# A change to a kernel

A Trainium2 kernel in Tile for eight cores. Each change is traced through the code before it is run; then its result is given, and at the end why.

## The reference

~~~python
import numpy as np
import jax
import jax.numpy as jnp
def _softmax(x, axis=-1):
    return jax.nn.softmax(x, axis=axis)
def _gelu(x):
    return jax.nn.gelu(x, approximate=True)
def _silu(x):
    return jax.nn.silu(x)
def _sigmoid(x):
    return jax.nn.sigmoid(x)
def _layernorm(x, axis=-1, eps=1e-05):
    m = jnp.mean(x, axis=axis, keepdims=True)
    v = jnp.var(x, axis=axis, keepdims=True)
    return (x - m) / jnp.sqrt(v + eps)
def _scatter_add(tgt, idx, src, axis=0):
    return tgt.at[idx].add(src)
def _segment_sum(src, seg, n):
    return jax.ops.segment_sum(src, seg, n)
kernel_name = 'mk_adj_resnorm_d1_adj_r2_b3974e'
def setup_float32(seed: int=0):
    np.random.seed(seed)
    _w = jnp.asarray
    def _rec_inputs():
        import jax
        import jax.numpy as jnp
        _gk = jax.random.key(0)
        x = -0.0002928 + 1 * jax.random.normal(jax.random.fold_in(_gk, 1), (2048, 512), jnp.float32)
        _w = (1.0 + jnp.arange(2048, dtype=jnp.float32)) ** (-0.5)
        _w = _w / _w.mean()
        _pij = jnp.clip(0.00195312 * _w[:, None] * _w[None, :], 0.0, 1.0)
        _a = jax.random.uniform(jax.random.fold_in(_gk, 2), (2048, 2048)) < _pij
        _af = _a.astype(jnp.float32)
        adj = _af
        return (x, adj)
    x, adj = _rec_inputs()
    def _L0_gnn_setup():
        import jax, jax.numpy as jnp
        import numpy as np
        N = 2048
        D_IN = 512
        H = 16
        DH = D_IN // H
        ALPHA = 0.2
        MASK_VAL = -65500.0
        key = jax.random.key(0)
        ks = jax.random.split(key, 7)
        x = jax.random.normal(ks[0], (N, D_IN), dtype=jnp.float32)
        adj = jax.random.randint(ks[1], (N, N), 0, 2).astype(jnp.float32)
        s = 1.0 / np.sqrt(D_IN)
        W_seq = jax.random.normal(ks[2], (D_IN, D_IN), dtype=jnp.float32) * s
        a1 = jax.random.normal(ks[3], (DH,), dtype=jnp.float32) / np.sqrt(DH)
        a2 = jax.random.normal(ks[4], (DH,), dtype=jnp.float32) / np.sqrt(DH)
        W_out = jax.random.normal(ks[5], (D_IN, D_IN), dtype=jnp.float32) * s
        b_out = jax.random.normal(ks[6], (D_IN,), dtype=jnp.float32) * 0.01
        return {'x': x, 'adj': adj, 'W_seq': W_seq, 'a1': a1, 'a2': a2, 'W_out': W_out, 'b_out': b_out}
    _L0_gnn_all = _L0_gnn_setup()
    _L0_gnn_in = {k: v for k, v in _L0_gnn_all.items() if k in ('W_seq', 'a1', 'a2', 'W_out', 'b_out')}
    del _L0_gnn_all
    return {'x': x, 'adj': adj, 'L0_gnn_W_seq': _L0_gnn_in['W_seq'], 'L0_gnn_a1': _L0_gnn_in['a1'], 'L0_gnn_a2': _L0_gnn_in['a2'], 'L0_gnn_W_out': _L0_gnn_in['W_out'], 'L0_gnn_b_out': _L0_gnn_in['b_out']}
def reference_float32(x, adj, L0_gnn_W_seq, L0_gnn_a1, L0_gnn_a2, L0_gnn_W_out, L0_gnn_b_out):
    import jax
    import jax.numpy as jnp
    def _L0_gnn_ref(x, adj, W_seq, a1, a2, W_out, b_out):
        import jax, jax.numpy as jnp
        import numpy as np
        N = 2048
        D_IN = 512
        H = 16
        DH = D_IN // H
        ALPHA = 0.2
        MASK_VAL = -65500.0
        seq = (x @ W_seq).reshape(N, H, DH)
        score1 = jnp.einsum('nhd,d->hn', seq, a1)
        score2 = jnp.einsum('nhd,d->hn', seq, a2)
        scores = score1[:, :, None] + score2[:, None, :]
        scores = jax.nn.leaky_relu(scores, negative_slope=ALPHA)
        scores = scores + (1.0 - adj)[None, :, :] * MASK_VAL
        attn = jax.nn.softmax(scores, axis=-1)
        hidden = jnp.einsum('hij,jhd->ihd', attn, seq).reshape(N, D_IN)
        hidden = hidden @ W_out + b_out
        return jax.nn.elu(hidden)
    x = _layernorm(x + _L0_gnn_ref(x, adj, L0_gnn_W_seq, L0_gnn_a1, L0_gnn_a2, L0_gnn_W_out, L0_gnn_b_out), axis=-1)
    return x
_drawn_inputs = setup_float32
def setup_float32(seed=0):
    import zlib
    import numpy as np
    out = dict(_drawn_inputs(seed))
    spreads = {}
    factors = {'L0_gnn_b_out': 7.183}
    for name, (base, spread) in spreads.items():
        noise = np.random.default_rng([zlib.crc32(name.encode()), seed]).standard_normal(out[name].shape)
        drawn = base * np.exp(spread * noise) if base else spread * noise
        out[name] = jnp.asarray(drawn.astype(out[name].dtype))
    for name, factor in factors.items():
        out[name] = (out[name] * factor).astype(out[name].dtype)
    return out
def setup_inputs():
    return {k: jnp.asarray(v).astype(jnp.bfloat16) for k, v in setup_float32(0).items()}
def reference(**inputs):
    out = reference_float32(**{k: v.astype(jnp.float32) for k, v in inputs.items()})
    return jax.tree.map(lambda v: v.astype(jnp.bfloat16), out)
~~~

## The kernel

This version passes the check below.

~~~python
import contextlib
import concourse.bass as bass
import concourse.tile as tile
from concourse import mybir
from concourse.libnrt import PhysicalAddress, get_dma_mask_from_physical, logical_to_physical_core_id
from concourse.masks import make_identity
A = mybir.AluOpType
ACT = mybir.ActivationFunctionType
AX = mybir.AxisListType
ET = mybir.EngineType
BF = mybir.dt.bfloat16
F32 = mybir.dt.float32
G8 = [list(range(8))]
NJ = 16
NI = 16
W33 = 33
BANKS = ((0, 6), (6, 11), (11, 16))
NACT = (0, 0, 2, 0, 2, 0, 2, 2, 0, 2, 2, 0, 2, 2, 0, 0)
SAFE = 20.0
HALVES = (0, 1, 2, 3, 5)
def bank(it):
    b = 0 if it < 6 else 1 if it < 11 else 2
    return b, it - BANKS[b][0]
def input_shard_spec():
    return {"L0_gnn_W_seq": (None, ("core_a", "core_b", "hbm"))}
def exact_attention(tc, xT, w, waf, wa, ident, adj, hid):
    nc = tc.nc
    with (
        tc.sbuf_pool(name="xone", bufs=1) as op,
        tc.sbuf_pool(name="xrow", bufs=2) as rp,
        tc.psum_pool(name="xps", bufs=2) as ps,
    ):
        lo = op.tile([128, 4, 4], BF, name="lo")
        for q in range(2):
            nc.vector.tensor_tensor(out=lo[:, :, q * 2:q * 2 + 2], in0=waf[:, q].rearrange("p (k h) -> p k h", h=2),
                                    in1=wa[:, :, q * 2:q * 2 + 2], op=A.subtract)
        parts = [(v, k) for v in (wa, lo) for k in range(4)]
        zero = op.tile([128, 128], BF, name="zero")
        nc.vector.memset(zero[:], 0.0)
        V = op.tile([128, NJ, 64], BF, name="V")
        s2 = op.tile([128, 2, 2048], F32, name="s2")
        s1 = op.tile([128, NI, 2], F32, name="s1")
        with tc.For_i(0, NJ, 1) as c:
            rows = bass.ds(c * 128, 128)
            pv = ps.tile([128, 512], F32, name="a")
            for k in range(4):
                nc.tensor.matmul(pv[:, 0:64], xT[:, k, rows], w[:, k, :], start=(k == 0), stop=(k == 3))
            nc.vector.tensor_copy(out=V[:, bass.ds(c, 1), :].rearrange("p c d -> p (c d)"), in_=pv[:, 0:64])
            sc = ps.tile([128, 512], F32, name="b")
            for n, (v, k) in enumerate(parts):
                nc.tensor.matmul(sc[:, 0:2], xT[:, k, rows], v[:, k, 0:2], start=(n == 0), stop=(n == 7))
            nc.vector.tensor_copy(out=s1[:, bass.ds(c, 1), :].rearrange("p c h -> p (c h)"), in_=sc[:, 0:2])
        for h in range(2):
            with tc.For_i(0, 2048, 512) as q:
                cols = bass.ds(q, 512)
                sc = ps.tile([128, 512], F32, name="a")
                for n, (v, k) in enumerate(parts):
                    nc.tensor.matmul(sc[:], v[:, k, 2 + h:3 + h].to_broadcast([128, 128]), xT[:, k, cols],
                                     start=(n == 0), stop=(n == 7))
                nc.vector.tensor_copy(out=s2[:, h, cols], in_=sc[:])
        with tc.For_i(0, NI, 1) as it, tc.For_i(0, 2, 1) as h:
            arow = rp.tile([128, 2048], BF, name="arow")
            nc.sync.dma_start(out=arow[:], in_=adj[bass.ds(it * 128, 128), :])
            z = rp.tile([128, 2048], F32, name="z")
            m = rp.tile([128, 4], F32, name="m")
            nc.vector.tensor_copy(out=m[:, 3:4], in_=s1[:, bass.ds(it, 1), bass.ds(h, 1)].rearrange("p c h -> p (c h)"))
            nc.vector.tensor_scalar(out=z[:], in0=s2[:, bass.ds(h, 1), :].rearrange("p h i -> p (h i)"),
                                    scalar1=m[:, 3:4], scalar2=None, op0=A.add)
            nc.vector.scalar_tensor_tensor(out=z[:], in0=z[:], scalar=0.2, in1=z[:], op0=A.mult, op1=A.max)
            nb = rp.tile([128, 2048], F32, name="nb")
            nc.vector.tensor_scalar(out=nb[:], in0=arow[:], scalar1=-1.0, scalar2=65500.0, op0=A.add, op1=A.mult)
            nc.vector.tensor_tensor(out=z[:], in0=z[:], in1=nb[:], op=A.add)
            nc.vector.tensor_reduce(out=m[:, 0:1], in_=z[:], axis=AX.X, op=A.max)
            nc.vector.tensor_scalar(out=m[:, 0:1], in0=m[:, 0:1], scalar1=-1.0, scalar2=None, op0=A.mult)
            P = rp.tile([128, 2048], BF, name="P")
            nc.scalar.activation(out=P[:], in_=z[:], func=ACT.Exp, bias=m[:, 0:1], scale=1.0, accum_out=m[:, 1:2])
            nc.vector.reciprocal(out=m[:, 2:3], in_=m[:, 1:2])
            o = ps.tile([128, 512], F32, name="b")
            nc.tensor.matmul(o[:, 0:32], zero[:], V[:, 0, 0:32], start=True, stop=False, skip_group_check=True)
            with tc.For_i(0, NJ, 1) as c:
                pt = ps.tile([128, 128], BF, name="c")
                nc.tensor.transpose(pt[:], P[:, bass.ds(c * 128, 128)], ident[:])
                PT = rp.tile([128, 128], BF, name="PT")
                nc.vector.tensor_copy(out=PT[:], in_=pt[:])
                nc.tensor.matmul(o[:, 0:32], PT[:], V[:, bass.ds(c, 1), bass.ds(h * 32, 32)].rearrange("p c d -> p (c d)"),
                                 start=False, stop=False, skip_group_check=True)
            nc.vector.tensor_scalar(out=hid[:, bass.ds(it, 1), bass.ds(h * 32, 32)].rearrange("p i d -> p (i d)"),
                                    in0=o[:, 0:32], scalar1=m[:, 2:3], scalar2=None, op0=A.mult)
def kernel(tc, ins, outs):
    nc = tc.nc
    x, adj = ins["x"], ins["adj"]
    out = outs[0]
    with (
        tc.sbuf_pool(name="const", bufs=1) as cp,
        tc.sbuf_pool(name="keep", bufs=1) as kp,
    ):
        w = cp.tile([128, 4, 64], BF, name="w")
        nc.scalar.dma_start(out=w[:], in_=ins["L0_gnn_W_seq"].rearrange("(k p) c -> p k c", p=128))
        a12 = cp.tile([128, 2, 32], BF, name="a12")
        nc.scalar.dma_start(out=a12[:, 0, :], in_=ins["L0_gnn_a1"][:].partition_broadcast(128))
        nc.scalar.dma_start(out=a12[:, 1, :], in_=ins["L0_gnn_a2"][:].partition_broadcast(128))
        nc.scalar.preload_act_table_set("natural_log_exp_and_others")
        wo = kp.tile([128, 4, 512], BF, name="wo")
        bo = cp.tile([1, 512], BF, name="bo")
        xn = kp.tile([128, 2, 512], BF, name="xn")
        hid = kp.tile([128, NI, 64], BF, name="hid")
        hall = kp.tile([128, 2, 8, 64], BF, name="hall")
        ones = cp.tile([128, 256], BF, name="ones")
        nc.vector.memset(ones[:], 1.0)
        ident = cp.tile([128, 128], BF, name="ident")
        make_identity(nc, ident[:])
        eps = cp.tile([128, 1], F32, name="eps")
        nc.gpsimd.memset(eps[:], 1e-5)
        with contextlib.ExitStack() as attention:
            bp = attention.enter_context(tc.sbuf_pool(name="big", bufs=1))
            main = contextlib.ExitStack()
            mpool = main.enter_context(tc.sbuf_pool(name="mm", bufs=6))
            ppool = main.enter_context(tc.sbuf_pool(name="pm", bufs=4))
            wk = main.enter_context(tc.psum_pool(name="work", bufs=2))
            xT = bp.tile([128, 4, 2048], BF, name="xT")
            aT = bp.tile([128, NJ, 2048], BF, name="aT")
            ih_ = [slice(0, 1024), slice(1024, 2048)]
            for k in range(0, 4, 2):
                nc.sync.dma_start_transpose(xT[:, k:k + 2, ih_[0]], x[ih_[0], k * 128:(k + 2) * 128])
            nc.sync.dma_start_transpose(aT[:, 0:2, ih_[0]], adj[ih_[0], 0:256])
            for k in range(0, 4, 2):
                nc.sync.dma_start_transpose(xT[:, k:k + 2, ih_[1]], x[ih_[1], k * 128:(k + 2) * 128])
            nc.sync.dma_start_transpose(aT[:, 0:2, ih_[1]], adj[ih_[1], 0:256])
            pid = nc.sync.partition_id()
            own = nc.tensor.partition_id() * 256
            for c in range(2, NJ, 2):
                nc.sync.dma_start_transpose(aT[:, c:c + 2, :], adj[:, c * 128:(c + 2) * 128])
            nc.sync.dma_start(out=wo[:], in_=ins["L0_gnn_W_out"].rearrange("(k p) c -> p k c", p=128))
            nc.sync.dma_start(out=bo[:], in_=ins["L0_gnn_b_out"][None, :])
            nc.sync.dma_start(out=xn[:], in_=x[bass.ds(pid * 256, 256), :].rearrange("(g p) f -> p g f", p=128))
            wa = cp.tile([128, 4, 4], BF, name="wa")
            prod = cp.tile([128, 2, 8, 32], F32, name="prod")
            waf = cp.tile([128, 2, 8], F32, name="waf")
            wv = w[:].rearrange("p k (h d) -> p (k h) d", d=32)
            for s in range(2):
                eng = nc.vector if s == 0 else nc.gpsimd
                eng.tensor_tensor(
                    out=prod[:, s], in0=wv, in1=a12[:, s, None, :].to_broadcast([128, 8, 32]), op=A.mult)
            for s in range(2):
                nc.vector.tensor_reduce(out=waf[:, s], in_=prod[:, s], axis=AX.X, op=A.add)
                nc.vector.tensor_copy(
                    out=wa[:, :, s * 2:(s + 1) * 2], in_=waf[:, s].rearrange("p (k h) -> p k h", h=2))
            R = bp.tile([128, 2, 2, 1024], BF, name="R")
            G = [cp.tile([128, 8, 2], F32, name=f"G{i}") for i in range(2)]
            nG = [cp.tile([128, 8, 2], F32, name=f"nG{i}") for i in range(2)]
            Fx = [cp.tile([128, 8, 2], F32, name=f"F{i}") for i in range(2)]
            VF = [bp.tile([128, 4, 2, W33], BF, name=f"VF{i}") for i in range(4)]
            VE = [bp.tile([128, 4, 2 * W33], BF, name=f"VE{i}") for i in range(4)]
            smax = cp.tile([128, 2], F32, name="smax")
            cu = cp.tile([128, 2 * W33], BF, name="cu")
            wide = cp.tile([128, 1], BF, name="wide")
            wide_i = cp.tile([1, 1], mybir.dt.int32, name="wide_i")
            emo = cp.tile([128, 2], F32, name="emo")
            em = cp.tile([128, 8, 2], F32, name="em")
            Us = bp.tile([128, NI, 2 * W33], BF, name="Us")
            rec = cp.tile([128, NI, 2], F32, name="rec")
            Ms, Ps = {}, {}
            def keyside_mm(ps, i, ks):
                for k in ks:
                    for c in range(8):
                        nc.tensor.matmul(ps[:, c, :], xT[:, k, (i * 8 + c) * 128:(i * 8 + c + 1) * 128], wa[:, k, :],
                                         start=(k == 0 and c == 0), stop=(k == 3), skip_group_check=True)
            def keyside_act(ps, i):
                nc.scalar.activation(out=G[i][:], in_=ps[:, :, 2:4], func=ACT.Exp, scale=0.8)
                nc.scalar.activation(out=Fx[i][:], in_=ps[:, :, 2:4], func=ACT.Exp, scale=0.2)
                nc.gpsimd.tensor_scalar(out=nG[i][:], in0=G[i][:], scalar1=-1.0, scalar2=None, op0=A.mult)
            def keyside_max(ps, i):
                nc.vector.tensor_reduce(out=smax[:, i:i + 1], in_=ps[:], axis=AX.XY, op=A.max,
                                        apply_absolute_value=True)
            def values_mm(pv, q):
                for c in range(4):
                    for k in range(4):
                        nc.tensor.matmul(pv[:, c].rearrange("p h d -> p (h d)"),
                                         xT[:, k, (q * 4 + c) * 128:(q * 4 + c + 1) * 128], w[:, k, :],
                                         start=(k == 0), stop=(k == 3))
            def values_dve(pv, q):
                fs = Fx[q // 2][:, (q % 2) * 4:(q % 2) * 4 + 4, :]
                nc.vector.tensor_tensor(out=VF[q][:, :, :, 0:32], in0=pv[:],
                                        in1=fs[:, :, :, None].to_broadcast([128, 4, 2, 32]), op=A.mult)
            def values_pool(q):
                sl = slice((q % 2) * 4, (q % 2) * 4 + 4)
                nc.gpsimd.tensor_copy(out=VF[q][:, :, :, 32], in_=Fx[q // 2][:, sl, :])
                nc.gpsimd.tensor_tensor(out=VE[q][:].rearrange("p c (h w) -> p c h w", w=W33), in0=VF[q][:],
                                        in1=G[q // 2][:, sl, :, None].to_broadcast([128, 4, 2, W33]), op=A.mult)
            def new_m(c):
                if c not in Ms:
                    Ms[c] = mpool.tile([128, 2, 2, 1024], BF, name="M")
                return Ms[c]
            def new_p(c):
                if c not in Ps:
                    Ps[c] = ppool.tile([128, 2, 2, 1024], BF, name="P")
                return Ps[c]
            def max_op(c, h, halves):
                M = new_m(c)
                o = M[:, :, h, :] if len(halves) == 2 else M[:, halves[0], h, :]
                r = R[:, :, h, :] if len(halves) == 2 else R[:, halves[0], h, :]
                if h < NACT[c]:
                    nc.scalar.activation(out=o, in_=r, func=ACT.Relu, bias=nG[c // 8][:, c % 8, h:h + 1], scale=1.0)
                else:
                    nc.vector.tensor_scalar(out=o, in0=r, scalar1=G[c // 8][:, c % 8, h:h + 1], scalar2=None, op0=A.max)
            def max_act(c, halves=(0, 1)):
                for h in range(NACT[c]):
                    max_op(c, h, halves)
            def max_dve(c, halves=(0, 1)):
                for h in (1, 0):
                    if h >= NACT[c]:
                        max_op(c, h, halves)
            def mask(eng, c, ih, hs):
                a, b = hs[0], hs[-1] + 1
                if b - a == 1:
                    eng.tensor_tensor(out=new_p(c)[:, ih, a, :], in0=Ms[c][:, ih, a, :], in1=aT[:, c, ih_[ih]], op=A.mult)
                else:
                    eng.tensor_tensor(out=new_p(c)[:, ih, a:b], in0=Ms[c][:, ih, a:b],
                                      in1=aT[:, c, None, ih_[ih]].to_broadcast([128, 2, 1024]), op=A.mult)
            RQ = [(1, 0), (1, 1), (0, 0), (0, 1)]
            def r_mm(rps, ih, n, ks):
                h, f = RQ[n]
                o = ih * 1024 + f * 512
                for k in ks:
                    nc.tensor.matmul(rps[n][:], wa[:, k, h:h + 1].to_broadcast([128, 128]), xT[:, k, o:o + 512],
                                     start=(k == 0), stop=(k == 3))
            def r_exp(rps, ih, n):
                h, f = RQ[n]
                nc.scalar.activation(out=R[:, ih, h, f * 512:(f + 1) * 512], in_=rps[n][:], func=ACT.Exp, scale=-0.8)
            with tc.manual_schedule(engines={ET.PE, ET.DVE, ET.Activation, ET.Pool}):
                with tc.psum_pool(name="pro", bufs=6) as pro:
                    dm = pro.tile([128, 512], F32, name="pp")
                    for _ in range(18):
                        nc.tensor.matmul(dm[:, 0:256], ones[:, 0:128], ones[:], start=True, stop=True)
                    rps = [pro.tile([128, 512], F32, name="pp") for _ in range(4)]
                    kps = wk.tile([128, 8, 4], F32, name="wkps")
                    for ks in ((0, 1), (2, 3)):
                        r_mm(rps, 0, 0, ks)
                        r_mm(rps, 0, 1, ks)
                        keyside_mm(kps, 0, ks)
                    for n in (2, 3):
                        r_mm(rps, 0, n, range(4))
                    r_exp(rps, 0, 0)
                    r_exp(rps, 0, 1)
                    keyside_act(kps, 0)
                    r_exp(rps, 0, 2)
                    r_exp(rps, 0, 3)
                    pv = wk.tile([128, 4, 2, 32], F32, name="wkps")
                    values_mm(pv, 0)
                    max_op(0, 1, (0,))
                    mask(nc.gpsimd, 0, 0, (1,))
                    keyside_max(kps, 0)
                    for c in HALVES[1:]:
                        if NACT[c] < 2:
                            max_op(c, 1, (0,))
                    mask(nc.gpsimd, 1, 0, (1,))
                    max_op(0, 0, (0,))
                    max_op(1, 0, (0,))
                    mask(nc.vector, 0, 0, (0,))
                    values_dve(pv, 0)
                    values_pool(0)
                    mask(nc.vector, 1, 0, (0,))
                    for c in HALVES[2:]:
                        if not NACT[c]:
                            max_op(c, 0, (0,))
                        max_act(c, (0,))
                    rps = [pro.tile([128, 512], F32, name="pp") for _ in range(4)]
                    kps1 = wk.tile([128, 8, 4], F32, name="wkps")
                    for n in range(4):
                        r_mm(rps, 1, n, (0, 1))
                    keyside_mm(kps1, 1, (0, 1))
                    for n in range(4):
                        r_mm(rps, 1, n, (2, 3))
                    keyside_mm(kps1, 1, (2, 3))
                    for n in range(4):
                        r_exp(rps, 1, n)
                    keyside_act(kps1, 1)
                with tc.psum_pool(name="acc", bufs=1, reuse_waits="tile") as accp:
                    Uacc = [accp.tile([128, n - m, 2, W33], F32, name=f"U{i}") for i, (m, n) in enumerate(BANKS)]
                    Aacc = [accp.tile([128, n - m, 2, W33], F32, name=f"A{i}") for i, (m, n) in enumerate(BANKS)]
                    def adj_ve(c):
                        n = NACT[c] * W33
                        for it in range(NI) if n else ():
                            b, o = bank(it)
                            nc.tensor.matmul(Aacc[b][:, o].rearrange("p h w -> p (h w)")[:, 0:n],
                                             aT[:, c, it * 128:(it + 1) * 128], VE[c // 4][:, c % 4, 0:n],
                                             start=False, stop=False, skip_group_check=True)
                    def acc_mm(acc, src, c, its, first):
                        for it in its:
                            b, o = bank(it)
                            for h in range(2):
                                nc.tensor.matmul(acc[b][:, o, h, :],
                                                 src[c][:, it // 8, h, (it % 8) * 128:(it % 8 + 1) * 128],
                                                 VF[c // 4][:, c % 4, h, :], start=(first and o == 0 and h == 0),
                                                 stop=False, skip_group_check=True)
                    half = [range(NI // 2), range(NI // 2, NI)]
                    def degrees(js):
                        for j in js:
                            for g in range(2):
                                nc.tensor.matmul(dg[:, g, 0:1], aT[:, j, bass.ds(own + g * 128, 128)], ones[:, 0:1],
                                                 start=(j == 0 and g == 0), stop=(j == NJ - 1), skip_group_check=True)
                    def u_mm(c, its=range(NI)):
                        acc_mm(Uacc, Ms, c, its, c == 0)
                    def a_mm(c, its=range(NI)):
                        acc_mm(Aacc, Ps, c, its, c == 0)
                    for c in range(NJ):
                        last = c == NJ - 1
                        if 2 < c < 12:
                            adj_ve(c)
                        if c == 3:
                            adj_ve(2)
                        if c == 0:
                            for e in range(4):
                                u_mm(e, half[0])
                            for e in range(2):
                                a_mm(e, half[0])
                        if c == 0:
                            for h in (1, 0):
                                for e in HALVES:
                                    if h >= NACT[e]:
                                        max_op(e, h, (1,))
                            for e in HALVES:
                                max_act(e, (1,))
                            keyside_max(kps1, 1)
                        for e in (c + 1,) if c < 11 else (12, 13) if c == 11 else (14, 15) if c == 12 else ():
                            if e not in HALVES:
                                max_act(e)
                                max_dve(e)
                        if c < NJ - 1:
                            mask(nc.gpsimd, c, 1, (1,))
                        if c >= 2:
                            mask(nc.vector, c, 0, (0, 1))
                        if c == 13:
                            nc.vector.tensor_scalar(out=emo[:], in0=dg[:, :, 0], scalar1=0.0, scalar2=None, op0=A.is_equal)
                        mask(nc.vector, c, 1, (0,) if c < NJ - 1 else (0, 1))
                        if c in (1, 4, 6):
                            q = (1, 4, 6).index(c) + 1
                            pv = wk.tile([128, 4, 2, 32], F32, name="wkps")
                            values_mm(pv, q)
                            values_dve(pv, q)
                            values_pool(q)
                        if c < 4:
                            u_mm(c, half[1])
                        elif c <= 12:
                            u_mm(c)
                        if 2 <= c <= 12:
                            a_mm(c - 2, half[1] if c <= 3 else range(NI))
                        if c == 3:
                            dg = wk.tile([128, 2, 256], F32, name="wkps")
                        if c >= 3:
                            degrees(range(4) if c == 3 else (c,) if c < 12 else range(12, NJ) if c == 12 else ())
                        if c == 12:
                            u_mm(15)
                            a_mm(11)
                            u_mm(13)
                            adj_ve(12)
                        if c == 13:
                            a_mm(12)
                            u_mm(14)
                            for it in range(NI):
                                b, o = bank(it)
                                nc.tensor.matmul(Uacc[b][:, o].rearrange("p h d -> p (h d)"), ones[:, 0:128], cu[:],
                                                 start=False, stop=False, skip_group_check=True)
                            adj_ve(13)
                        if c == 14:
                            a_mm(13)
                            adj_ve(14)
                        if c == 6:
                            nc.vector.tensor_scalar(out=smax[:, 0:1], in0=smax[:, 0:1], scalar1=smax[:, 1:2],
                                                    scalar2=None, op0=A.max)
                            nc.vector.tensor_scalar(out=wide[:], in0=smax[:, 0:1], scalar1=SAFE, scalar2=None, op0=A.is_le)
                        if c == 7:
                            fl = wk.tile([1, 1], F32, name="wkps")
                            nc.tensor.matmul(fl[:], wide[:], ones[:, 0:1], start=True, stop=True)
                            nc.vector.tensor_scalar(out=wide_i[:], in0=fl[:], scalar1=128.0, scalar2=None, op0=A.is_lt)
                        if c == 9:
                            cps = wk.tile([128, 2 * W33], F32, name="wkps")
                            order = [j for j in sorted(range(NJ), key=lambda j: -NACT[j]) if NACT[j]]
                            for j in order:
                                n = NACT[j] * W33
                                nc.tensor.matmul(cps[:, 0:n], ones[:, 0:128], VE[j // 4][:, j % 4, 0:n],
                                                 start=(j == order[0]), stop=(j == order[-1]), skip_group_check=True)
                        if c == 10:
                            nc.gpsimd.memset(hall[:, 0, 0, 0:1], 0.0)
                            nc.gpsimd.memset(em[:], 0.0)
                        if c == 13:
                            with tc.collective(replica_groups=G8, shared_outs=[em[:]], sems=1) as cc:
                                cc.remote_dma_broadcast_einops(em[:], emo[:], remote_sem=cc.sems[0],
                                                               repeat="R p f -> S p R f")
                                cc.wait_inc(cc.sems[0], 16, acquire=[em[:]])
                        if c == 11:
                            nc.vector.tensor_scalar(out=cu[:], in0=cps[:], scalar1=1.0 / 64, scalar2=None, op0=A.mult)
                            nc.vector.scalar_tensor_tensor(out=cu[64:128], in0=cps[64:128], scalar=1.0 / 64,
                                                           in1=cu[64:128], op0=A.mult, op1=A.subtract)
                    for it in range(NI):
                        b, o = bank(it)
                        nc.scalar.activation(out=Us[:, it, :], in_=Uacc[b][:, o].rearrange("p h w -> p (h w)"),
                                             func=ACT.Copy, scale=em[:, it // 2, it % 2:it % 2 + 1])
                    a_mm(NJ - 2)
                    a_mm(NJ - 1)
                    for it in range(NI):
                        b, o = bank(it)
                        nc.tensor.matmul(Aacc[b][:, o].rearrange("p h w -> p (h w)"), ident[:], Us[:, it, :],
                                         start=False, stop=False, skip_group_check=True)
                    for _ in range(5):
                        dm = wk.tile([128, 512], F32, name="wkps")
                        nc.tensor.matmul(dm[:], ident[:], aT[:, 0, 0:512], start=True, stop=True)
                    def recip(b):
                        m, n = BANKS[b]
                        nc.vector.reciprocal(out=rec[:, m:n], in_=Aacc[b][:, :, :, 32])
                    def scale(b):
                        m, n = BANKS[b]
                        nc.vector.tensor_tensor(out=hid[:, m:n].rearrange("p i (h d) -> p i h d", d=32),
                                                in0=Aacc[b][:, :, :, 0:32],
                                                in1=rec[:, m:n, :, None].to_broadcast([128, n - m, 2, 32]), op=A.mult)
                    recip(0)
                    scale(0)
                    recip(1)
                    recip(2)
                    scale(1)
                    scale(2)
            main.close()
            flag = nc.values_load(wide_i[0:1, 0:1], min_val=0, max_val=1)
            with tc.If(flag != 0, preferred_fallthrough_block=False):
                exact_attention(tc, xT, w, waf, wa, ident, adj, hid)
        with (
            tc.sbuf_pool(name="tail", bufs=1, reuse_waits="tile") as bp,
            tc.psum_pool(name="fin", bufs=1, reuse_waits="tile") as dp_,
        ):
            yo = [bp.tile([128, 512], BF, name=f"yo{g}") for g in range(2)]
            po = [[dp_.tile([128, 256], F32, name=f"po{g}{f}") for f in range(2)] for g in range(2)]
            cs = [slice(0, 256), slice(256, 512)]
            for g in range(2):
                for f in range(2):
                    nc.tensor.matmul(po[g][f][:], ones[0:1, 0:128], bo[:, cs[f]], start=True, stop=False)
            with tc.collective(replica_groups=G8, shared_outs=[hall[:]], sems=1) as cc:
                inc = cc.remote_dma_broadcast_einops(hall[:], hid[:], remote_sem=cc.sems[0],
                                                     rearrange="R p (S g) f -> S p g R f", sizes={"g": 2})
                cc.wait_inc(cc.sems[0], 16, acquire=[hall[:]])
            pt = [dp_.tile([128, 4, 128], BF, name=f"pt{g}") for g in range(2)]
            hT = [bp.tile([128, 4, 128], BF, name=f"hT{g}") for g in range(2)]
            t = [bp.tile([128, 512], F32, name=f"t{g}") for g in range(2)]
            y = [bp.tile([128, 512], F32, name=f"y{g}") for g in range(2)]
            yb = [bp.tile([128, 512], BF, name=f"yb{g}") for g in range(2)]
            st = [bp.tile([128, 2, 6], F32, name=f"st{g}") for g in range(2)]
            mv = [bp.tile([128, 2], F32, name=f"mv{g}") for g in range(2)]
            rs = [bp.tile([128, 1], F32, name=f"rs{g}") for g in range(2)]
            def expo(g, f):
                nc.scalar.activation(out=t[g][:, cs[f]], in_=po[g][f][:], func=ACT.Exp)
            def relu_x(g, f):
                nc.vector.scalar_tensor_tensor(out=y[g][:, cs[f]], in0=po[g][f][:], scalar=0.0, in1=xn[:, g, cs[f]],
                                               op0=A.max, op1=A.add)
            def elu(g, f):
                nc.vector.scalar_tensor_tensor(out=yb[g][:, cs[f]], in0=t[g][:, cs[f]], scalar=1.0, in1=y[g][:, cs[f]],
                                               op0=A.min, op1=A.add)
            def stats(g, f):
                nc.vector.bn_stats(out=st[g][:, f, :], in_=yb[g][:, cs[f]])
            def aggr(g):
                nc.vector.bn_aggr(out=mv[g][:], in_=st[g][:])
            def rstd(g):
                nc.scalar.activation(out=rs[g][:], in_=mv[g][:, 1:2], func=ACT.Ln, bias=eps[:], scale=1.0)
                nc.scalar.activation(out=rs[g][:], in_=rs[g][:], func=ACT.Exp, scale=-0.5)
            def norm(g):
                nc.vector.tensor_scalar(out=yo[g][:], in0=yb[g][:], scalar1=mv[g][:, 0:1], scalar2=rs[g][:],
                                        op0=A.subtract, op1=A.mult)
            with tc.manual_schedule(engines={ET.DVE, ET.Activation, ET.PE}):
                for g in range(2):
                    for k in range(4):
                        nc.tensor.transpose(pt[g][:, k, :], hall[:, g, 2 * k:2 * k + 2, :].rearrange("p r f -> p (r f)"), ident[:])
                nc.vector.tensor_copy(out=hT[0][:], in_=pt[0][:])
                nc.scalar.copy(out=hT[1][:], in_=pt[1][:])
                for g in range(2):
                    for f in range(2):
                        for k in range(4):
                            nc.tensor.matmul(po[g][f][:], hT[g][:, k, :], wo[:, k, cs[f]], start=False,
                                             stop=(k == 3))
                for g in range(2):
                    relu_x(g, 0)
                    expo(g, 0)
                    relu_x(g, 1)
                    expo(g, 1)
                    if g:
                        norm(0)
                    elu(g, 0)
                    elu(g, 1)
                    stats(g, 0)
                    stats(g, 1)
                    aggr(g)
                    rstd(g)
                norm(1)
            ev = [bp.tile([128, 8, 512], BF, name=f"ev{g}") for g in range(2)]
            ov = out.rearrange("(r g p) f -> g p r f", g=2, r=8)
            parts = [(0, slice(0, 64)), (0, slice(64, 128)), (1, slice(0, 64)), (1, slice(64, 128))]
            with tc.collective(replica_groups=G8, shared_outs=[ev[0][:], ev[1][:]], sems=4) as cc:
                for arm in tc.SwitchCoreId([ET.Pool, ET.SP], n=128):
                    rank = arm.logical % 8
                    if rank:
                        dp = logical_to_physical_core_id(arm.logical - rank, 0)
                        dst = PhysicalAddress.from_phys(dp)
                        mask = get_dma_mask_from_physical(int(arm) % 128, dp)
                        for n, (g, ps) in enumerate(parts):
                            cc.remote_dma(ev[g][ps, rank, :], yo[g][ps, :], remote_sem=cc.sems[n], pid=dst.pnc,
                                          routing_id=dst.rid, dma_engine_mask=mask)
                    else:
                        cc.wait_entry_barrier(synchronizes=[ev[0][:], ev[1][:]])
                        tot = sum(
                            bin(get_dma_mask_from_physical(
                                logical_to_physical_core_id(arm.logical + r, 0), int(arm) % 128)).count("1")
                            for r in range(1, 8))
                        for n, (g, ps) in enumerate(parts):
                            if n % 2 == 0:
                                nc.sync.dma_start(out=ov[g][:, 0, :], in_=yo[g][:])
                            cc.wait_inc(cc.sems[n], tot, acquire=[ev[g][ps]])
                            nc.sync.dma_start(out=ov[g][ps, 1:8, :], in_=ev[g][ps, 1:8, :])
~~~

## The check

Each version is built for the chip and then run in the instruction-level simulator with its race detector on. The run must end, and the outputs must be finite and agree with the reference within bounds. A version can fail by a data race, a semaphore race, a deadlock, NaN or inf, wrong values, a read of memory that it has not written, or a refusal by the build. The simulator fills memory that was never written with NaN and refuses most reads of bytes that still belong to an earlier tile. Tile gives a tile its slot at its first write; tiles of one tag take their slots in the order in which the code first writes them, while other ready work may be reordered; a deadlock over slots is found when the kernel is built.

## Change 1, to the kernel above

~~~diff
--- before.py
+++ after.py
@@ -111,6 +111,8 @@
         make_identity(nc, ident[:])
         eps = cp.tile([128, 1], F32, name="eps")
         nc.gpsimd.memset(eps[:], 1e-5)
+        mhalf = cp.tile([128, 1], F32, name="mhalf")
+        nc.gpsimd.memset(mhalf[:], -0.5)
         with contextlib.ExitStack() as attention:
             bp = attention.enter_context(tc.sbuf_pool(name="big", bufs=1))
             main = contextlib.ExitStack()
@@ -350,10 +352,11 @@
                         if c >= 3:
                             degrees(range(4) if c == 3 else (c,) if c < 12 else range(12, NJ) if c == 12 else ())
                         if c == 12:
+                            adj_ve(12)
+                            adj_ve(13)
+                            a_mm(11)
                             u_mm(15)
-                            a_mm(11)
                             u_mm(13)
-                            adj_ve(12)
                         if c == 13:
                             a_mm(12)
                             u_mm(14)
@@ -361,7 +364,6 @@
                                 b, o = bank(it)
                                 nc.tensor.matmul(Uacc[b][:, o].rearrange("p h d -> p (h d)"), ones[:, 0:128], cu[:],
                                                  start=False, stop=False, skip_group_check=True)
-                            adj_ve(13)
                         if c == 14:
                             a_mm(13)
                             adj_ve(14)
@@ -402,7 +404,7 @@
                         b, o = bank(it)
                         nc.tensor.matmul(Aacc[b][:, o].rearrange("p h w -> p (h w)"), ident[:], Us[:, it, :],
                                          start=False, stop=False, skip_group_check=True)
-                    for _ in range(5):
+                    for _ in range(6):
                         dm = wk.tile([128, 512], F32, name="wkps")
                         nc.tensor.matmul(dm[:], ident[:], aT[:, 0, 0:512], start=True, stop=True)
                     def recip(b):
@@ -432,13 +434,16 @@
             cs = [slice(0, 256), slice(256, 512)]
             for g in range(2):
                 for f in range(2):
+                    if g:
+                        nc.tensor.matmul(po[g][f][:], ident[:], wo[:, 0, cs[f]], start=True, stop=True)
+                        nc.tensor.matmul(po[g][f][:], ident[:], wo[:, 0, cs[f]], start=True, stop=True)
                     nc.tensor.matmul(po[g][f][:], ones[0:1, 0:128], bo[:, cs[f]], start=True, stop=False)
             with tc.collective(replica_groups=G8, shared_outs=[hall[:]], sems=1) as cc:
                 inc = cc.remote_dma_broadcast_einops(hall[:], hid[:], remote_sem=cc.sems[0],
                                                      rearrange="R p (S g) f -> S p g R f", sizes={"g": 2})
                 cc.wait_inc(cc.sems[0], 16, acquire=[hall[:]])
-            pt = [dp_.tile([128, 4, 128], BF, name=f"pt{g}") for g in range(2)]
-            hT = [bp.tile([128, 4, 128], BF, name=f"hT{g}") for g in range(2)]
+            pt = [[dp_.tile([128, 2, 128], BF, name=f"pt{g}{f}") for f in range(2)] for g in range(2)]
+            hT = [[bp.tile([128, 2, 128], BF, name=f"hT{g}{f}") for f in range(2)] for g in range(2)]
             t = [bp.tile([128, 512], F32, name=f"t{g}") for g in range(2)]
             y = [bp.tile([128, 512], F32, name=f"y{g}") for g in range(2)]
             yb = [bp.tile([128, 512], BF, name=f"yb{g}") for g in range(2)]
@@ -458,40 +463,49 @@
             def aggr(g):
                 nc.vector.bn_aggr(out=mv[g][:], in_=st[g][:])
             def rstd(g):
-                nc.scalar.activation(out=rs[g][:], in_=mv[g][:, 1:2], func=ACT.Ln, bias=eps[:], scale=1.0)
-                nc.scalar.activation(out=rs[g][:], in_=rs[g][:], func=ACT.Exp, scale=-0.5)
+                if g:
+                    nc.scalar.activation(out=rs[g][:], in_=mv[g][:, 1:2], func=ACT.Ln, bias=eps[:], scale=1.0)
+                    nc.scalar.activation(out=rs[g][:], in_=rs[g][:], func=ACT.Exp, scale=-0.5)
+                else:
+                    nc.gpsimd.tensor_scalar(out=rs[g][:], in0=mv[g][:, 1:2], scalar1=1e-5, scalar2=None, op0=A.add)
+                    nc.gpsimd.tensor_tensor(out=rs[g][:], in0=rs[g][:], in1=mhalf[:], op=A.pow)
             def norm(g):
                 nc.vector.tensor_scalar(out=yo[g][:], in0=yb[g][:], scalar1=mv[g][:, 0:1], scalar2=rs[g][:],
                                         op0=A.subtract, op1=A.mult)
-            with tc.manual_schedule(engines={ET.DVE, ET.Activation, ET.PE}):
-                for g in range(2):
-                    for k in range(4):
-                        nc.tensor.transpose(pt[g][:, k, :], hall[:, g, 2 * k:2 * k + 2, :].rearrange("p r f -> p (r f)"), ident[:])
-                nc.vector.tensor_copy(out=hT[0][:], in_=pt[0][:])
-                nc.scalar.copy(out=hT[1][:], in_=pt[1][:])
-                for g in range(2):
-                    for f in range(2):
-                        for k in range(4):
-                            nc.tensor.matmul(po[g][f][:], hT[g][:, k, :], wo[:, k, cs[f]], start=False,
-                                             stop=(k == 3))
-                for g in range(2):
-                    relu_x(g, 0)
-                    expo(g, 0)
-                    relu_x(g, 1)
-                    expo(g, 1)
-                    if g:
-                        norm(0)
-                    elu(g, 0)
-                    elu(g, 1)
-                    stats(g, 0)
-                    stats(g, 1)
-                    aggr(g)
-                    rstd(g)
-                norm(1)
             ev = [bp.tile([128, 8, 512], BF, name=f"ev{g}") for g in range(2)]
             ov = out.rearrange("(r g p) f -> g p r f", g=2, r=8)
             parts = [(0, slice(0, 64)), (0, slice(64, 128)), (1, slice(0, 64)), (1, slice(64, 128))]
             with tc.collective(replica_groups=G8, shared_outs=[ev[0][:], ev[1][:]], sems=4) as cc:
+                with tc.manual_schedule(engines={ET.DVE, ET.Activation, ET.PE}):
+                    for g in range(2):
+                        for k in range(4):
+                            nc.tensor.transpose(pt[g][k // 2][:, k % 2, :], hall[:, g, 2 * k:2 * k + 2, :].rearrange("p r f -> p (r f)"), ident[:])
+                    nc.vector.tensor_copy(out=hT[0][0][:], in_=pt[0][0][:])
+                    nc.scalar.copy(out=hT[0][1][:], in_=pt[0][1][:])
+                    nc.vector.tensor_copy(out=hT[1][0][:], in_=pt[1][0][:])
+                    nc.scalar.copy(out=hT[1][1][:], in_=pt[1][1][:])
+                    for g in range(2):
+                        for f in range(2):
+                            for k in range(4):
+                                nc.tensor.matmul(po[g][f][:], hT[g][k // 2][:, k % 2, :], wo[:, k, cs[f]], start=False,
+                                                 stop=(k == 3))
+                    for g in range(2):
+                        relu_x(g, 0)
+                        expo(g, 0)
+                        relu_x(g, 1)
+                        expo(g, 1)
+                        if g:
+                            norm(0)
+                        elu(g, 0)
+                        if g == 0:
+                            stats(g, 0)
+                        elu(g, 1)
+                        if g:
+                            stats(g, 0)
+                        stats(g, 1)
+                        aggr(g)
+                        rstd(g)
+                    norm(1)
                 for arm in tc.SwitchCoreId([ET.Pool, ET.SP], n=128):
                     rank = arm.logical % 8
                     if rank:
~~~

### Trace

1. The diff, hunk by hunk.
   - `mhalf` is a new [128,1] F32 tile in pool `const`, memset to -0.5 on Pool.
   - At c == 12 the PE order becomes `adj_ve(12)`, `adj_ve(13)`, `a_mm(11)`, `u_mm(15)`, `u_mm(13)`. `adj_ve(13)` leaves c == 13. This touches Aacc, Uacc, Ms, Ps and VE[3].
   - The trailing dummy matmuls go from 5 to 6, tag `wkps`, bufs 2.
   - Two matmuls into each `po[1][f]` precede the bias matmul.
   - `pt` and `hT` become four tiles each, [128,2,128] BF.
   - `rstd(0)` moves to Pool as an add and a `pow`; `rstd(1)` stays on ScalarE.
   - The tail's manual schedule moves inside the `ev` collective; copies are split and `stats(1, 0)` moves after `elu(1, 1)`.

2. Does `mhalf` have a writer, and does it fit? `nc.gpsimd.memset(mhalf[:], -0.5)` writes all 128 partitions before any read. The only read is in `rstd(0)`, also on Pool, and each Q7 core reads the partitions it wrote itself. It adds 4 bytes plus padding. The attention phase holds about 96 KB in `big`, 49,152 in `mm`, 32,768 in `pm`, about 10 KB in `keep` and 5 to 6 KB in `const`: about 190 KiB against about 208 usable. It fits.

3. Are the operands of the moved `adj_ve(13)` ready at c == 12? It reads `VE[3][:, 1, 0:66]`, made by `values_pool(3)` at c == 6, and `aT[:, 13]`, loaded by the transposing DMAs. It writes Aacc with `start=False`. The three A banks are opened by `a_mm(0)`: it = 0 and it = 6 in half 0 at c = 0, it = 11 in half 1 at c = 2. No later matmul in these banks starts a group, so bringing the addition forward changes only the order of a sum. Each contribution still occurs once: adj_ve(2) at c = 3, 3 to 11 in the loop, 12 and 13 here. `adj_ve(14)` is empty because NACT[14] = 0.

4. Can the new PE order close a cycle over M or P slots? M has 6 slots: M14 takes M8's slot and M15 takes M9's. Their readers `u_mm(8)`, `u_mm(9)` and the masks of 8 and 9 precede c = 12 on PE, DVE and Pool. `u_mm(15)` waits for the max of 15, written at c == 12 ahead of the masks there. P has 4 slots: P12 takes P8's, whose `a_mm(8)` ran at c = 10; P13 takes P9's, read at c = 11; P14 takes P10's, read by `a_mm(10)` at c = 12; P15 takes P11's, read by `a_mm(11)`, also c = 12. `a_mm(11)` waits on the masks of c = 11, which need nothing from PE at c = 12. The last trips c = 13 and 14 retain `a_mm(12)` and `a_mm(13)`. No cycle.

5. The sixth dummy takes a `wkps` slot. Each `dm` has one PE writer and no reader, so slot n + 2 waits only on PE's own earlier matmul. Closed by queue order.

6. Do the extra matmuls contaminate `po[1][f]`? They write `ident.T @ wo[:, 0, cs[f]]`, 128 by 256 fp32 in a bank of its own. The bias matmul that follows on the same tile has `start=True`. The Trainium skill's PSUM page says that a first matmul clears the bank's bits and overwrites, and that matmul writes land in issue order. All 256 columns and 128 partitions are overwritten, since `ones[0:1, 0:128]` gives 128 output rows. Both operands were loaded well before: `wo` by DMA, `ident` by `make_identity`. The write-after-write on `po` is tracked, so the warm-ups cannot slip behind the bias.

7. Does `fin` still fit PSUM? Four `po` at 1 KiB and four `pt` at 512 B are each padded to one bank: 4 + 4 = 8 of 8. Are others open? `acc` and `pro` closed with their blocks, `wk` by `main.close()`, `xps` inside the `If`. Exactly full, and it fits.

8. Split transposes: k = 0 writes `pt[g][0][:, 0]`, k = 1 `pt[g][0][:, 1]`, k = 3 `pt[g][1][:, 1]`. Each is 128 bf16 columns in aligned pairs, so every element has its place. The four copies cover all four hT tiles, and the matmul reads `hT[g][k // 2][:, k % 2]` against `wo[:, k]`, the same k. DVE and ScalarE now read different banks, so they cannot collide; PE's transposes and each copy are ordered by the tile dependency.

9. Is Pool legal for `rstd(0)`? `mv` and `rs` are SBUF tiles, so the no-PSUM rule is respected. The add takes var + 1e-5; `pow` with -0.5 gives 1/sqrt, equal to exp(-0.5·ln(var + eps)). Variance is positive with eps, so no NaN. Input shapes are [128,1] F32 throughout. Whether Pool's tensor_tensor accepts `pow` the Trainium skill does not say; nothing printed forbids it, and this stays the residual doubt.

10. Does the Pool detour deadlock? DVE order: aggr(0), relu_x(1,0), relu_x(1,1), norm(0). norm(0) waits on Pool, and Pool waits only on aggr(0), ahead of it. relu_x(1, ·) waits on PE alone. Pool's core switch reads `yo`, hence follows norm, hence follows `rs[0]`; its dependency prevents it from overtaking the two Pool instructions. DVE, ScalarE and PE are hand ordered; Pool is left to the scheduler.

11. The g = 1 statistics: `elu(1,0)`, `elu(1,1)`, `stats(1,0)`, `stats(1,1)`, `aggr(1)`. Both halves of `yb[1]` exist before use, and norm(1) follows `rstd(1)`.

12. Does the earlier collective entry free `ev` too soon? `ev` is listed in `shared_outs` and in `wait_entry_barrier(synchronizes=...)`. No tail computation reads or writes `ev`; only the remote writes and rank 0's stores do. Earlier owners of those bytes (`aT`, `xT`) finish with the attention block, and the shared-out declaration carries those waits. `hall`'s collective closes before `ev`'s opens, so they do not nest; their `sems` are 1 then 4. The `yo` sends still depend on norm, and `wait_inc(cc.sems[n], tot, ...)` is unaltered.

13. Weighing: no printed line yields a fault. The riskiest new access is peers writing `ev` while local tail work is still running; `shared_outs=[ev[0][:], ev[1][:]]` and the untouched status of `ev` in that work close it. The Pool `pow` is the remaining build risk. The forecast is a pass.

Verdict before the run: it passes the check (chance of passing: 83 in 100).

### Result

The version passed the check.

## Why change 1 passed

A near version gave wrong values:

~~~text
AssertionError: relative error 1.090602e-01 > 2e-2
assert 0.10906017045253004 < 0.02
~~~

From that version to this one:

~~~diff
--- before.py
+++ after.py
@@ -112,4 +112,6 @@
         eps = cp.tile([128, 1], F32, name="eps")
         nc.gpsimd.memset(eps[:], 1e-5)
+        mhalf = cp.tile([128, 1], F32, name="mhalf")
+        nc.gpsimd.memset(mhalf[:], -0.5)
         with contextlib.ExitStack() as attention:
             bp = attention.enter_context(tc.sbuf_pool(name="big", bufs=1))
@@ -466,5 +468,6 @@
                     nc.scalar.activation(out=rs[g][:], in_=rs[g][:], func=ACT.Exp, scale=-0.5)
                 else:
-                    nc.gpsimd.tensor_tensor(out=rs[g][:], in0=mv[g][:, 1:2], in1=eps[:], op=A.pow)
+                    nc.gpsimd.tensor_scalar(out=rs[g][:], in0=mv[g][:, 1:2], scalar1=1e-5, scalar2=None, op0=A.add)
+                    nc.gpsimd.tensor_tensor(out=rs[g][:], in0=rs[g][:], in1=mhalf[:], op=A.pow)
             def norm(g):
                 nc.vector.tensor_scalar(out=yo[g][:], in0=yb[g][:], scalar1=mv[g][:, 0:1], scalar2=rs[g][:],
~~~

The most fragile place is the new `rstd(0)`, which must give 1/sqrt(var + 1e-5) in two Pool instructions. The line that keeps it right is `nc.gpsimd.tensor_tensor(out=rs[g][:], in0=rs[g][:], in1=mhalf[:], op=A.pow)`, with the add of `1e-5` before it and `nc.gpsimd.memset(mhalf[:], -0.5)` as the exponent's writer.

The near version computed `in0=mv[g][:, 1:2], in1=eps[:], op=A.pow`. That raises the variance to the power 1e-5, which is about 1 for any ordinary variance. The g = 0 rows were then centred but hardly scaled, while g = 1 kept the Ln and Exp path. The output stayed finite, and the check reported "relative error 1.090602e-01 > 2e-2". The two runs differ only in `mhalf` and these lines, so the message is tied to the exponent.

The deciding rule is the layer norm's formula, read from the code. The run also shows that the build takes `pow` in a Pool tensor_tensor; the near version already got that far. Both Pool instructions use [128,1] operands from partition 0, so each core reads the `rs` and `mhalf` values it wrote itself; `mv` comes from DVE.

Elsewhere, the warm-up writes into `po[1][f]` are overwritten by the `start=True` bias matmul, and the split `pt` and the four `po` together fill exactly 8 banks.

On a chip. No chip run of this version is shown, and a pass in the simulator leaves that open.

The trace in hindsight. The forecast was right. Step 9 decided it: add, then `pow` with -0.5, equals exp(-0.5·ln(var + eps)). The result settles its open doubt, since Pool's tensor_tensor took `pow`; that part rested on a guess about the builder.

Step 4 is true in "`u_mm(8)`, `u_mm(9)` and the masks of 8 and 9 precede c = 12", although M is not first written in index order. The code first writes 0, 1, 3, 5, 2, then 4, 6 and on. From 6 the order is by index, so M14 and M15 do follow M8 and M9. The words stand.

Step 12 says of `ev` "Earlier owners of those bytes (`aT`, `xT`)"; the placement is not printed, so this is a guess.

Step 1 is false in "`stats(1, 0)` moves after `elu(1, 1)`": it already followed `elu(1, 1)` before the change. What moves is `stats(0, 0)`, now ahead of `elu(0, 1)`; it reads only the half of `yb[0]` that `elu(0, 0)` wrote, so the verdict is untouched.

To carry over. When a power on Pool replaces an Ln and Exp pair for a reciprocal root, check that the epsilon is added to the base and that the exponent operand holds -0.5, and find the instruction that writes it.
